# A change to a kernel

A Trainium2 kernel in Tile. Each change is traced through the code before it is run; then its result is given, and at the end why.

## The inputs

From the reference program:

~~~python
kernel_name = 'mk_adj_seq_d2_adj_512_3ed22e'
def setup_inputs(seed: int = 0):
    np.random.seed(seed)
    _w = jnp.asarray
    def _rec_inputs():
        import jax
        import jax.numpy as jnp
        _gk = jax.random.key(seed)
        x = 7.22e-05 + 1 * jax.random.normal(jax.random.fold_in(_gk, 1), (64, 256, 512), jnp.float32)
        _a = jax.random.bernoulli(jax.random.fold_in(_gk, 2), 0.03125, (64, 256, 256))
        _a = jnp.logical_or(_a, jnp.swapaxes(_a, -1, -2))
        _a = jnp.logical_or(_a, jnp.eye(256, dtype=bool))
        _af = _a.astype(jnp.float32)
        adj = _af
        return x, adj
    x, adj = _rec_inputs()
    def _L0_gnn_setup():
        import jax, jax.numpy as jnp
        import numpy as np
        BS, N, H = (8, 2048, 512)
        NEG_INF = -1000000000.0
        LEAKY_SLOPE = 0.01
        key = jax.random.key(seed)
        ks = jax.random.split(key, 8)
        feats = jax.random.normal(ks[0], (BS, N, H), dtype=jnp.float32)
        adj = jax.random.randint(ks[1], (BS, N, N), 0, 2).astype(jnp.float32)
        adj = jnp.maximum(adj, jnp.eye(N, dtype=jnp.float32)[None])
        s = 1.0 / np.sqrt(H)
        return {'feats': feats, 'adj_mat': adj, 'fc_w': jax.random.normal(ks[2], (H, H), dtype=jnp.float32) * s, 'fc_b': jax.random.normal(ks[3], (H,), dtype=jnp.float32) * s, 'q_w': jax.random.normal(ks[4], (1, H), dtype=jnp.float32) * s, 'q_b': jax.random.normal(ks[5], (1,), dtype=jnp.float32) * s, 'k_w': jax.random.normal(ks[6], (1, H), dtype=jnp.float32) * s, 'k_b': jax.random.normal(ks[7], (1,), dtype=jnp.float32) * s}
    _L0_gnn_all = _L0_gnn_setup()
    _L0_gnn_in = {k: v for k, v in _L0_gnn_all.items() if k in ('fc_w', 'fc_b', 'q_w', 'q_b', 'k_w', 'k_b', )}
    del _L0_gnn_all
    def _L1_gnn_setup():
        import jax, jax.numpy as jnp
        import numpy as np
        NUM_HEADS = 8
        EPS = 1e-09
        key = jax.random.key(seed)
        ks = jax.random.split(key, 8)
        B, N, D = (2, 2048, 512)
        s = 1.0 / np.sqrt(D)
        x = jax.random.normal(ks[0], (B, N, D), dtype=jnp.float32)
        adjacency = jax.random.uniform(ks[1], (B, N, N), dtype=jnp.float32)
        W_q = jax.random.normal(ks[2], (D, D), dtype=jnp.float32) * s
        W_k = jax.random.normal(ks[3], (D, D), dtype=jnp.float32) * s
        W_v = jax.random.normal(ks[4], (D, D), dtype=jnp.float32) * s
        b_q = jnp.zeros((D,), jnp.float32)
        b_k = jnp.zeros((D,), jnp.float32)
        b_v = jnp.zeros((D,), jnp.float32)
        w_g = jax.random.normal(ks[5], (2 * D,), dtype=jnp.float32) * (1.0 / np.sqrt(2 * D))
        b_g = jnp.zeros((), jnp.float32)
        return {'x': x, 'adjacency': adjacency, 'W_q': W_q, 'b_q': b_q, 'W_k': W_k, 'b_k': b_k, 'W_v': W_v, 'b_v': b_v, 'w_g': w_g, 'b_g': b_g}
    _L1_gnn_all = _L1_gnn_setup()
    _L1_gnn_in = {k: v for k, v in _L1_gnn_all.items() if k in ('W_q', 'b_q', 'W_k', 'b_k', 'W_v', 'b_v', 'w_g', 'b_g', )}
    del _L1_gnn_all
    return {
        "x": x,
        "adj": adj,
        "L0_gnn_fc_w": _L0_gnn_in["fc_w"],
        "L0_gnn_fc_b": _L0_gnn_in["fc_b"],
        "L0_gnn_q_w": _L0_gnn_in["q_w"],
        "L0_gnn_q_b": _L0_gnn_in["q_b"],
        "L0_gnn_k_w": _L0_gnn_in["k_w"],
        "L0_gnn_k_b": _L0_gnn_in["k_b"],
        "L1_gnn_W_q": _L1_gnn_in["W_q"],
        "L1_gnn_b_q": _L1_gnn_in["b_q"],
        "L1_gnn_W_k": _L1_gnn_in["W_k"],
        "L1_gnn_b_k": _L1_gnn_in["b_k"],
        "L1_gnn_W_v": _L1_gnn_in["W_v"],
        "L1_gnn_b_v": _L1_gnn_in["b_v"],
        "L1_gnn_w_g": _L1_gnn_in["w_g"],
        "L1_gnn_b_g": _L1_gnn_in["b_g"],
    }
~~~

## The kernel

This version passes the check below. Parts that the changes do not touch are left out, as marked.

~~~python
# ... lines 1 to 3 stand in the diff
from concourse import act_sets
from concourse import mybir
from concourse.bass import ts
from concourse.masks import make_identity
from concourse._compat import with_exitstack
F32 = mybir.dt.float32
I32 = mybir.dt.int32
AF = mybir.ActivationFunctionType
ALU = mybir.AluOpType
AX = mybir.AxisListType
ENGINES = {getattr(mybir.EngineType, e) for e in ("PE", "DVE", "Activation", "Pool", "SP")}
P = 128
# ... lines 16 to 18 left out
def kernel_body(
# ... lines 20 to 22 left out
    adj: bass.AP,
# ... lines 24 to 38 left out
):
    nc = tc.nc
    NB, N, D = x.shape
    NH = 8
    HD = D // NH
    B = 32
    RS = P // 4
    NC = D // P
    TPG = N // P
    GP = 2
    T = GP * TPG
    TOK = GP * N
    NG = NB // GP
    SCALE = 1.0 / HD**0.5
    HALF = D // 2
    xf = x.rearrange("b n d -> (b n) d")
    af = adj.rearrange("b n m -> (b n) m")
    of = out.rearrange("b n d -> (b n) d")
    const = ctx.enter_context(tc.tile_pool(name="const", bufs=1))
    both = [i for i, a in enumerate(act_sets.SETS) if a.name == "natural_log_exp_and_others"]
    nc.scalar.add_instruction(
        mybir.InstLoadActFuncSet(
            name=nc.get_next_instruction_name(), act_func_set_id=both[0], ins=[], outs=[]
        )
    )
    ident = const.tile([P, P], F32, tag="ident", name="ident")
    make_identity(nc, ident)
    eps = const.tile([P, 1], F32, tag="eps", name="eps")
    nc.gpsimd.memset(eps, 1e-9)
    def column(src, tag, pool=const, q=nc.sync):
# ... lines 69 to 71 left out
    def row(src, tag, pool=const):
        n = src.shape[0]
        t = pool.tile([P, n], F32, tag=tag, name=tag)
        nc.sync.dma_start(t, src.unsqueeze(0).to_broadcast([P, n]))
        return t
    def weights(src, tag, pool):
        t = pool.tile([P, NC, D], F32, tag=tag, name=tag)
        nc.sync.dma_start(t, src.rearrange("(c p) d -> p c d", p=P))
        return t
    def transposed_weights(w, pool, psum, copy):
        t = pool.tile([P, NC, D], F32, tag="fcT", name="fcT")
        for hc in range(NC):
            pt = psum.tile([P, 512], F32, tag="bank", name=f"pfc_{hc}")
            for oc in range(NC):
                nc.tensor.transpose(pt[:, ts(oc, P)], w[:, oc, ts(hc, P)], ident)
            copy(t[:, hc, :], pt)
        return t
# ... lines 89 to 97 stand in the diff
            one = main.enter_context(tc.tile_pool(name="one", bufs=1))
# ... lines 99 to 111 stand in the diff
                return psc.tile([P, 2, 512], F32, tag="pair", name=name)
            dram = main.enter_context(
                tc.tile_pool(name="dram", bufs=2, space=bass.MemoryType.DRAM)
            )
            drams = main.enter_context(
                tc.tile_pool(name="drams", bufs=4, space=bass.MemoryType.DRAM)
            )
            def load_adj(g):
                a_sb = one.tile([P, TPG, GP * N // B, B], F32, tag="adj", name=f"adj_{g}")
                src = af[ts(g, TOK), :].rearrange(
                    "(b r) (j q c) -> q r j b c", r=B, q=P // B, c=B
                )
                for q in range(P // B):
                    nc.sync.dma_start(a_sb[q * B : (q + 1) * B], src[q])
                return a_sb
            def load_x(g):
                x_sb = one.tile([P, T, D], F32, tag="x", name=f"x_{g}")
                nc.sync.dma_start(x_sb, xf[ts(g, TOK), :].rearrange("(t p) d -> p t d", p=P))
                return x_sb
            ones = const.tile([P, 2, RS], F32, tag="ones", name="ones")
# ... lines 132 to 137 stand in the diff
            def rows_of_chunks(vectors, name, tag):
                t = one.tile([NC * len(vectors), P], F32, tag=tag, name=name)
                for n, v in enumerate(vectors):
                    nc.sync.dma_start(t[n * NC : (n + 1) * NC, :], v.rearrange("(c p) -> c p", p=P))
                return t
            rows_0 = rows_of_chunks([q_w[0], k_w[0], fc_b], "rows_0", "sms")
            x_0 = load_x(0)
            rows_1 = rows_of_chunks([b_q, b_v], "rows_1", "sms1")
            qb = row(q_b, "qb")
            kb = row(k_b, "kb")
            adj_0 = load_adj(0)
            cols_0 = const.tile([P, 3 * NC], F32, tag="cols_0", name="cols_0")
            cols_1 = const.tile([P, 2 * NC], F32, tag="cols_1", name="cols_1")
            qw_col, kw_col, fcb_col = (cols_0[:, ts(n, NC)] for n in range(3))
            bq_col, bv_col = (cols_1[:, ts(n, NC)] for n in range(2))
            def columns(rows, cols, name):
                n = rows.shape[0]
                pt = bank(name)
                nc.tensor.transpose(pt[:, 0:n], rows, ident[0:n, 0:n])
                nc.vector.tensor_copy(cols, pt[:, 0:n])
            wq_sb = weights(W_q, "wq", wts)
            wk_sb = weights(W_k, "wk", wts)
            wv_sb = weights(W_v, "wv", wts)
            wgc_row = row(w_g[D : 2 * D], "wgc_row")
            def rows_of_x():
                pr = bank("rows_qk")[0:2, :]
# ... lines 164 to 168 left out
                rows = one.tile([2, D], F32, tag="junk", name="rows_qk_sb")
                nc.scalar.copy(rows, pr)
                return rows
            def spread_rows(rows):
                for n, dst in enumerate((wq_row, wk_row)):
                    pt = bank(f"row_{n}")
                    nc.tensor.matmul(
                        pt, lhsT=ident[0:2, n : n + 1].to_broadcast([2, P]), rhs=rows,
                        start=True, stop=True,
                    )
                    nc.scalar.copy(dst, pt)
            def constant():
                both = two.tile([P, NC], F32, tag="c", name="qk_col")
                part = two.tile([P, 2, T], F32, tag="kq", name="qk_fcb")
                nc.vector.tensor_tensor(both, qw_col, kw_col, ALU.add)
                nc.vector.tensor_tensor(both, both, fcb_col, ALU.mult)
                nc.vector.tensor_reduce(part[:, 0, 0:1], both, AX.X, ALU.add)
                pk = bank("pk")
                nc.tensor.matmul(
                    pk[:, 0:1], lhsT=part[:, 0, 0:1].to_broadcast([P, P]), rhs=ones[:, 0, 0:1],
                    start=True, stop=True,
                )
                return lambda: nc.vector.scalar_tensor_tensor(
                    kqc, pk[:, 0:1], qb, kb, ALU.add, ALU.add
                )
            def constants_of_projections():
                pc = bank("pc")[:, 0:HALF]
                for c in range(NC):
                    for n, (w, o) in enumerate(((wq_sb, 0), (wq_sb, 1), (wv_sb, 0), (wv_sb, 1))):
                        nc.tensor.matmul(
                            pc[ts(n, RS), :], lhsT=fcb_col[:, c : c + 1].to_broadcast([P, RS]),
                            rhs=w[:, c, o * HALF : (o + 1) * HALF],
# ... lines 201 to 207 stand in the diff
                    for m in range(2):
                        nc.tensor.transpose(pt[:, ts(m, P)], rows[:, ts(m, P)], ident)
                    cols = pt[:, 0 : 2 * P].rearrange("p (m n r) -> p n m r", m=2, r=RS)
                    for n, col in enumerate((bq_col, bq_col, bv_col, bv_col)):
                        half = col[:, ts(n % 2, 2)]
                        nc.vector.tensor_tensor(half, half, cols[:, n, :, 0], ALU.add)
                    nc.vector.tensor_tensor(bv_col, bv_col, fcb_col, ALU.add)
                return add
            def block(w, r, c):
                return w[:, 2 * r : 2 * r + 2, c * HALF : (c + 1) * HALF]
            def blocks_of_weights(w, name):
                a11, a12, a21, a22 = (block(w, f, o) for o, f in ((0, 0), (0, 1), (1, 0), (1, 1)))
                s = wts.tile([P, 3, 2, HALF], F32, tag=f"{name}_s", name=f"{name}_s")
                a_w[name] = {1: a11, 2: a12, 3: s[:, 2], 4: a22, 5: a21, 6: s[:, 0], 7: s[:, 1]}
                return [
                    lambda: nc.vector.tensor_tensor(s[:, 1], a11, a21, ALU.subtract),
                    lambda: nc.vector.tensor_tensor(a21, a21, a22, ALU.add),
# ... lines 225 to 227 left out
            def blocks_of_tokens(xT, name):
                b11, b12, b21, b22 = (block(xT, f, k) for f, k in ((0, 0), (0, 1), (1, 0), (1, 1)))
                s = one.tile([P, 4, 2, N], F32, tag="tb", name=name)
# ... lines 231 to 234 left out
            def blocks_of_x1(xp, name):
                def by_pieces(b):
                    return b.rearrange("p (a n m) -> p a n m", a=P // B, m=B)
                def by_chunks(b):
                    return b.rearrange("p (t c n) -> p c t n", t=TPG, c=2)
                def place(b):
                    return b.rearrange("p (n a m) -> p a n m", a=P // B, m=B)
                b11, b12, b21, b22 = (xp[:, f, k] for f, k in ((0, 0), (0, 1), (1, 0), (1, 1)))
                s = one.tile([P, 4, TPG * HALF], F32, tag="tb", name=name)
# ... lines 244 to 246 left out
                xc = one.tile([P, 3, TPG * HALF], F32, tag="xT", name=f"{name}_c")
# ... lines 248 to 251 left out
                def moving(b):
                    return b.rearrange("p (a t c m) -> p c t a m", a=P // B, t=TPG, m=B)
# ... lines 254 to 258 left out
            class Product:
                def __init__(self, name, a, b, out, rows, bias=None):
                    self.name, self.a, self.b, self.out = name, a, b, out
                    self.rows, self.bias = rows, bias
                def add(self, n, dst, start):
                    a, b = a_w[self.a][n], self.b[n]
                    l, r = (b, a) if self.rows else (a, b)
                    for m in range(2):
                        for k in range(2):
# ... lines 268 to 272 left out
                            nc.tensor.matmul(
                                o, lhsT=lk[:, ts(m, P)] if len(lk.shape) == 2 else lk[:, m], rhs=rk,
                                start=(start and m == 0 and k == 0), stop=(m == 1 and k == 1),
                                skip_group_check=True,
                            )
                def fresh(self, n):
                    dst = bank(f"{self.name}_{n}").rearrange("p (m k) -> p m k", m=2)
# ... lines 280 to 294 left out
                def sum(self, o, k, src, s):
                    nc.vector.tensor_tensor(self.out(o, k), src, s, ALU.add)
# ... lines 297 to 314 left out
                def p3(self):
                    self.add(3, self.r, False)
                    self.read(self.out(0, 1), self.r, 0)
                def p4(self):
                    self.add(4, self.r2, False)
                def sum_10(self):
                    self.sum(1, 0, self.r2, self.s2)
            class Mixed(Product):
# ... lines 323 to 332 left out
                def sum(self, o, k, src, s):
                    dst = self.out(o, k)
                    for m in range(2):
                        nc.vector.scalar_tensor_tensor(
                            dst[:, m], src[:, m], self.recip[:, TPG * k + m : TPG * k + m + 1],
                            s[:, m], ALU.mult, ALU.add,
                        )
                def p3(self):
# ... lines 341 to 343 left out
            def dot_rows(src, w_row, init, dst, name):
                junk = one.tile([P, D], F32, tag="junk", name=name)
                nc.vector.tensor_tensor_reduce(
                    out=junk, in0=src, in1=w_row, scale=1.0, scalar=init,
                    op0=ALU.mult, op1=ALU.add, accum_out=dst,
                )
            class Group:
                def __init__(self, g):
                    self.g = g
                    self.kq = two.tile([P, 2, T], F32, tag="kq", name=f"kq_{g}")
# ... lines 354 to 357 left out
                def dot_k(self, t):
                    dot_rows(
                        self.x[:, t, :], wk_row, kqc, self.kq[:, 0, t : t + 1], f"jk_{self.g}_{t}"
                    )
                def dot_q(self, t):
                    dot_rows(
                        self.x[:, t, :], wq_row, 0.0, self.kq[:, 1, t : t + 1], f"jq_{self.g}_{t}"
                    )
                def adjt(self):
                    g = self.g
                    self.am = two.tile([P, TPG, GP, N], F32, tag="am", name=f"am_{g}")
                    self.e0 = one.tile([P, TPG, GP, N], F32, tag="e0", name=f"e0_{g}")
                    flat = "p j g i -> p (j g i)"
                    am, e0 = self.am.rearrange(flat), self.e0.rearrange(flat)
                    nc.vector.transpose(am, self.a.rearrange("p j b c -> p (j b c)"))
                    nc.vector.tensor_scalar(e0, am, 1.0, 1e9, ALU.subtract, ALU.mult)
# ... lines 374 to 376 left out
                def queries(self):
                    pt = bank(f"qrow_{self.g}")
                    for t in range(T):
                        nc.tensor.transpose(
                            pt[:, ts(t, P)], self.kq[:, 1, t : t + 1].to_broadcast([P, P]),
                            ident,
                        )
                    self.qrow = one.tile([P, P, T], F32, tag="qrow", name=f"qrow_{self.g}")
                    nc.scalar.copy(self.qrow.rearrange("p n t -> p t n"), pt.rearrange("p (t n) -> p t n", t=T))
                def spread(self):
                    q = dram.tile([TOK], F32, tag="q", name=f"q_{self.g}")
                    nc.sync.dma_start(q.rearrange("(p t) -> p t", p=P), self.kq[:, 1, :])
                    self.qrow = one.tile([P, P, T], F32, tag="qrow", name=f"qrow_{self.g}")
                    nc.sync.dma_start(
                        self.qrow.rearrange("p n t -> p (n t)"),
                        q.unsqueeze(0).to_broadcast([P, TOK]),
                    )
                def weights(self, jc):
                    e = self.e0[:, jc].rearrange("p g i -> p (g i)")
                    for gr in range(GP):
                        t = gr * TPG + jc
                        eg = self.e0[:, jc, gr].rearrange("p (t n) -> p t n", t=TPG)
                        nc.vector.scalar_tensor_tensor(
                            eg, self.qrow[:, :, ts(gr, TPG)].rearrange("p n t -> p t n"),
                            self.kq[:, 0, t : t + 1], eg, ALU.add, ALU.add,
                        )
# ... lines 403 to 409 stand in the diff
                            nc.tensor.matmul(
                                sm[ts(t, RS), :], lhsT=ones[:, 0, :], rhs=self.e0[:, jc, gr, ts(ic, P)],
                                start=(jc == 0), stop=(jc == TPG - 1), tile_position=(0, t * RS),
                            )
                    self.sms = one.tile([P, P], F32, tag="sms", name=f"sms_{self.g}")
                    nc.scalar.copy(self.sms, sm)
                def recip(self):
                    pt = bank(f"rc_{self.g}")[:, 0:P]
                    nc.tensor.transpose(pt, self.sms, ident)
                    nc.vector.reciprocal(
                        recip0[:, self.g, :], pt.rearrange("p (t r) -> p t r", t=T)[:, :, 0]
                    )
                def mix(self, c):
                    g = self.g
                    if c == 0:
                        def of_tokens(src):
                            return lambda o, k: src[
                                :, TPG * k : TPG * (k + 1), o * HALF : (o + 1) * HALF
                            ]
                        self.yT = one.tile([P, NC, TOK], F32, tag="xT", name=f"yT_{g}")
# ... lines 430 to 433 left out
                    y = bank(f"y_{g}_{c}")
                    for gr in range(GP):
                        for j in range(TPG):
                            nc.tensor.matmul(
                                y[:, ts(gr, N)], lhsT=self.x[:, gr * TPG + j, ts(c, P)],
                                rhs=self.e0[:, j, gr, :],
                                start=(gr == 0 and j == 0), stop=(gr == GP - 1 and j == TPG - 1),
                                skip_group_check=True,
                            )
                    nc.scalar.copy(self.yT[:, c, :], y)
                def features_first(self):
                    g = self.g
                    xT = one.tile([P, NC, TOK], F32, tag="qT", name=f"xT_{g}")
                    fp = one.tile([P, T, D], F32, tag="v", name=f"fp_{g}")
                    for t in range(T):
                        pt = bank(f"xTp_{g}_{t}")
                        for c in range(NC):
                            nc.tensor.transpose(pt[:, ts(c, P)], self.x[:, t, ts(c, P)], ident)
# ... lines 452 to 456 left out
                    fcT = transposed_weights(fc_nat, wts, ps, nc.scalar.copy)
                    for t in range(T):
                        self.dot_q(t)
                    def product(t):
                        pp = bank(f"fp_{g}_{t}")
# ... lines 462 to 522 left out
                def send(self, o, k):
                    x1 = self.x[:, TPG * k : TPG * (k + 1), o * HALF : (o + 1) * HALF]
                    xt = two.tile([P, TPG * HALF], F32, tag="xt", name=f"xt_{self.g}_{o}{k}")
# ... lines 526 to 533 left out
                def fetch(self, o, k, queue=nc.sync):
                    src = self.d[o, k].rearrange("(a r) (q n) -> q r a n", r=B, q=P // B)
                    dst = self.x1T[:, o, k].rearrange("(q r) (a n) -> q r a n", r=B, a=P // B)
# ... lines 537 to 554 left out
                def residual(self, gr):
# ... lines 556 to 565 left out
                def turn_residual(self, gr):
                    if gr == 0:
                        self.xb = {}
                    self.xb[gr] = two.tile([P, NC * N], F32, tag="xb", name=f"xb_{self.g}_{gr}")
                    nc.vector.transpose(self.xb[gr], self.xv.rearrange("p c i -> p (c i)"))
                def scores(self, u):
                    g, (gr, hg) = self.g, divmod(u, 2)
                    if u == 0:
                        self.e, self.esum, self.oTs, self.sms1 = {}, {}, {}, {}
                    for jc in range(TPG):
                        t = gr * TPG + jc
                        sc = pair(f"sc_{g}_{u}_{jc}").rearrange("p a (b i) -> p a b i", b=2)
                        for pr in range(2):
                            for par in range(2):
                                rows = slice(par * HD, (par + 1) * HD)
                                nc.tensor.matmul(
                                    sc[:, par, pr, :],
                                    lhsT=self.kT[rows, 2 * hg + pr, ts(t, P)],
                                    rhs=self.qT[rows, 2 * hg + pr, ts(gr, N)],
# ... lines 585 to 587 left out
                        if g == NG - 1 and u == 3:
                            if jc == 0:
                                last = one.tile([P, 2, 2, 2, N], F32, tag="x", name="e_last")
                            e = last[:, jc]
                        else:
                            e = six.tile([P, 2, 2, N], F32, tag="e", name=f"e_{g}_{u}_{jc}")
                        nc.scalar.activation(e, sc, AF.Exp, bias=self.c[:, t : t + 1], scale=SCALE)
                        self.e[u, jc] = e
                def factor(self, u, jc):
                    ef = self.e[u, jc].rearrange("p a b i -> p (a b) i")
                    nc.vector.tensor_tensor(
                        ef, ef,
                        self.am[:, jc, u // 2, :].unsqueeze(1).to_broadcast([P, 4, N]), ALU.mult,
                    )
                def both(self, u):
                    self.esum[u] = two.tile([P, 2, 2, N], F32, tag="es", name=f"es_{self.g}_{u}")
                    nc.vector.tensor_tensor(self.esum[u], self.e[u, 0], self.e[u, 1], ALU.add)
                def attend(self, gr):
                    g = self.g
                    self.oTs[gr] = one.tile([P, 2, 512], F32, tag="oTs", name=f"oTs_{g}_{gr}")
                    for hg in range(2):
                        po = bank(f"oT_{g}_{gr}_{hg}")
                        oT = po.rearrange("p (r i) -> p r i", r=2)
                        for pr in range(2):
                            for jc in range(TPG):
                                for par in range(2):
                                    h = 4 * hg + 2 * pr + par
                                    nc.tensor.matmul(
                                        oT[par * HD : (par + 1) * HD, pr, :],
                                        lhsT=self.v[:, gr * TPG + jc, ts(h, HD)],
                                        rhs=self.e[2 * gr + hg, jc][:, par, pr, :],
                                        start=(jc == 0),
# ... lines 620 to 625 stand in the diff
                    for hg in range(2):
                        for n in range(4):
                            nc.tensor.matmul(
                                sm[ts(n, RS), :], lhsT=ones[:, hg, :],
                                rhs=self.esum[2 * gr + hg][:, n // 2, n % 2, :],
# ... lines 631 to 637 stand in the diff
                    sm = bank(f"sm_{g}_{gr}")[:, 0:N]
                    for hg in range(2):
                        for jc in range(TPG):
                            for n in range(4):
                                nc.tensor.matmul(
                                    sm[ts(n, RS), :], lhsT=ones[:, hg, :],
                                    rhs=self.e[2 * gr + hg, jc][:, n // 2, n % 2, :],
# ... lines 645 to 651 stand in the diff
                    self.osb = two.tile([P, NC * N], F32, tag="osb", name=f"osb_{g}_{gr}")
# ... lines 653 to 681 stand in the diff
                    self.osb = two.tile([P, NC * N], F32, tag="osb", name=f"osb_{g}_{gr}")
                    for hg in range(2):
                        o = self.osb[:, ts(hg, 512)]
                        blocks = o.rearrange("p (m c) -> p m c", c=B)
# ... lines 686 to 692 stand in the diff
                        nc.vector.tensor_tensor(o, o, self.xb[gr][:, ts(hg, 512)], ALU.add)
                    self.store(gr, 2 * (nc.sync, nc.scalar) if gr else 4 * (nc.sync,))
                def store(self, gr, queues=4 * (nc.sync,)):
                    dst = of[ts(self.g * GP + gr, N), :].rearrange(
                        "(b r) (n q c) -> q r n b c", r=B, q=P // B, c=B
                    )
                    src = self.osb.rearrange("p (n b c) -> p n b c", n=NC, c=B)
# ... lines 700 to 706 stand in the diff
                                      "p g a h b -> p (g a h b)"), n0, n0 + n1)):
                    nc.vector.tensor_scalar(ok[:, a:b], src, R_LOW, None, ALU.is_ge)
                    nc.vector.scalar_tensor_tensor(
                        ok[:, a:b], src, R_HIGH, ok[:, a:b], ALU.is_le, ALU.mult
                    )
                okp = const.tile([P, 1], F32, tag=f"okp_{name}", name=f"okp_{name}")
                nc.vector.tensor_reduce(okp, ok, AX.X, ALU.min)
                if "all" in checked:
                    nc.vector.tensor_tensor(okp, okp, checked["all"], ALU.min)
                checked["all"] = okp
# ... lines 717 to 741 stand in the diff
                pk = bank("pok")
                nc.tensor.transpose(pk[0:1, 0:P], checked["all"], ident)
                def flag_ready():
                    oks = one.tile([1, 2], F32, tag="oks", name="oks")
# ... lines 746 to 752 stand in the diff
                        for piece in pieces.split():
                            name, *args = piece.split(":")
                            if group is None:
                                continue
                            target = group
                            if "." in name:
                                part, name = name.split(".")
                                target = getattr(group, part)
                            getattr(target, name)(*map(int, args))
                    return issue
                D, A, F, X = of(d), of(a), of(f), of(n)
                X("load_adj")
                if a is not None:
                    attention_and_layer_0(D, A, F, X, check)
                else:
                    f.features_first()
# ... lines 769 to 779 stand in the diff
                X("dot_k:0 dot_k:1")
                F("pk.sum_11")
# ... lines 782 to 788 stand in the diff
                    F("ratios_t:0 ratios_r:0 factor:2:0 factor:2:1 pv.p3 pv.p4 factor:3:0 pv.sum_10")
                    F("factor:3:1 attend:0 finish:0 sums_of_e:1 attend:1")
                    F("ratios_t:1 ratios_r:1 finish:1")
                    check_ranges()()
                    return
                X("add_eps")
                F("pv.p2 pv.p6")
# ... lines 796 to 801 stand in the diff
                warm = bank("warm")
                for n in range(6):
                    nc.tensor.matmul(warm[:, 0:P], lhsT=ident, rhs=ident, start=True, stop=True)
                columns(rows_0, cols_0, "cols_0")
                rows_qk = rows_of_x()
                k_constant = constant()
                d, a, a_w = None, None, {}
                for g in range(NG):
                    n = Group(g + 1) if g + 1 < NG else None
                    def check():
                        if d is not None and (d.g % NR == NR - 1 or d.g == NG - NR // 2 - 1):
                            in_range(d.g // NR * NR, d.g + 1, f"{d.g}")
                    step(d, a, f, n, check)
                    d, a, f = a, f, n
    def general(pool):
        w = dict(
            fcb_row=row(fc_b, "fcb_row", pool), bv_row=row(b_v, "bv_row", pool),
            wga_row=row(w_g[0:D], "wga_row", pool), wgc_row=row(w_g[D : 2 * D], "gwgc_row", pool),
# ... lines 820 to 826 left out
        with tc.tile_pool(name="gwps", bufs=2, space=bass.MemoryType.PSUM) as wps:
            fcT = transposed_weights(fc_nat, pool, wps, nc.vector.tensor_copy)
        with tc.For_i(0, NG, 1) as g, ExitStack() as stack:
            one = stack.enter_context(tc.tile_pool(name="gone", bufs=1))
            ps = stack.enter_context(
                tc.tile_pool(name="gps", bufs=4, space=bass.MemoryType.PSUM)
            )
            def bank(name):
                return ps.tile([P, 512], F32, tag="gbank", name=name)
            def tile_of(shape, name):
                return one.tile([P, *shape], F32, tag=name, name=name)
            tok = bass.ds(g * TOK, TOK)
            x_sb = tile_of([T, D], "gx")
            nc.sync.dma_start(x_sb, xf[tok, :].rearrange("(t p) d -> p t d", p=P))
            a_sb = tile_of([T, N], "ga")
            nc.sync.dma_start(a_sb, af[tok, :].rearrange("(t p) m -> p t m", p=P))
            def transposed(src, name):
                dst = tile_of([NC, TOK], name)
                for c in range(NC):
                    pt = bank(f"{name}p{c}")
                    for t in range(T):
                        nc.tensor.transpose(pt[:, ts(t, P)], src[:, t, ts(c, P)], ident)
                    nc.vector.tensor_copy(dst[:, c, :], pt)
                return dst
            def product(dst, lhsT, rhs):
                for c in range(NC):
                    nc.tensor.matmul(
                        dst, lhsT=lhsT(c), rhs=rhs(c), start=(c == 0), stop=(c == NC - 1)
                    )
            def dots(src, w_row, init, name):
                dst = tile_of([T], name)
                for t in range(T):
                    junk = tile_of([D], "gjunk")
# ... lines 860 to 864 left out
            def as_row(col, name):
# ... lines 866 to 870 left out
                dst = tile_of([TOK], name)
# ... lines 872 to 882 left out
            e0 = tile_of([T, N], "ge0")
            sm = tile_of([T], "gsm")
# ... lines 885 to 919 left out
            bm = tile_of([T, N], "gbm")
            nc.scalar.activation(bm, a_sb, AF.Ln, bias=eps)
            for t in range(T):
                nc.vector.scalar_tensor_tensor(
                    bm[:, t, :], crow[:, ts(t // TPG, N)], acol[:, t : t + 1], bm[:, t, :],
                    ALU.add, ALU.add,
# ... lines 926 to 928 left out
            for dst, wt, b, s in (
                (qT, w["wq_sb"], w["bq_col"], SCALE), (kT, w["wk_sb"], w["bk_col"], 1.0)
            ):
                for dc in range(NC):
                    pp = bank(f"gpp{dc}")
                    product(pp, lambda c: wt[:, c, ts(dc, P)], lambda c: x1T[:, c, :])
                    nc.vector.tensor_scalar(
                        dst[:, dc, :], pp, b[:, dc : dc + 1], s, ALU.add, ALU.mult
                    )
            v = tile_of([T, D], "gv")
            for t in range(T):
                pp = bank(f"gpv{t}")
                product(pp, lambda c: x1T[:, c, ts(t, P)], lambda c: w["wv_sb"][:, c, :])
                nc.vector.tensor_tensor(v[:, t, :], pp, w["bv_row"], ALU.add)
            og = tile_of([T, D], "gog")
            for t in range(T):
                j0 = (t // TPG) * TPG
                for h in range(NH):
                    rows = slice((h % 2) * HD, (h % 2 + 1) * HD)
                    sc = bank(f"gsc{t}_{h}")
                    nc.tensor.matmul(
                        sc[:, 0:N], lhsT=qT[rows, h // 2, ts(t, P)],
                        rhs=kT[rows, h // 2, j0 * P : j0 * P + N], start=True, stop=True,
                    )
                    e = tile_of([N], "ge")
                    nc.vector.tensor_tensor(e, sc[:, 0:N], bm[:, t, :], ALU.add)
                    s1 = tile_of([1], "gs1")
                    softmax(e, s1)
                    nc.vector.reciprocal(s1, s1)
                    pt = bank(f"get{t}_{h}")
                    for j in range(TPG):
                        nc.tensor.transpose(pt[:, ts(j, P)], e[:, ts(j, P)], ident)
                    eT = tile_of([N], "geT")
                    nc.vector.tensor_copy(eT, pt[:, 0:N])
                    o = bank(f"go{t}_{h}")
                    for j in range(TPG):
                        nc.tensor.matmul(
                            o[:, 0:HD], lhsT=eT[:, ts(j, P)], rhs=v[:, j0 + j, ts(h, HD)],
                            start=(j == 0), stop=(j == TPG - 1),
                        )
                    nc.vector.scalar_tensor_tensor(
                        og[:, t, ts(h, HD)], o[:, 0:HD], s1, x1[:, t, ts(h, HD)],
                        ALU.mult, ALU.add,
# ... lines 972 to 978 stand in the diff
        with tc.tile_pool(name="gw", bufs=1) as pool:
            general(pool)
_INS = [
    "x", "adj",
    "L0_gnn_fc_w", "L0_gnn_fc_b", "L0_gnn_q_w", "L0_gnn_q_b", "L0_gnn_k_w", "L0_gnn_k_b",
    "L1_gnn_W_q", "L1_gnn_b_q", "L1_gnn_W_k", "L1_gnn_b_k", "L1_gnn_W_v", "L1_gnn_b_v",
    "L1_gnn_w_g", "L1_gnn_b_g",
]
_OUTS = [((64, 256, 512), "float32")]
def kernel(**inputs):
    import numpy as _np
    import concourse.bacc as _bacc
    import concourse.tile as _tile
    from concourse import mybir as _mybir
    from concourse.bass_utils import run_bass_kernel_spmd as _run
    nc = _bacc.Bacc("TRN2", target_bir_lowering=False, num_devices=1)
    arrays, args = {}, []
    for name in _INS:
# ... lines 997 to 1000 left out
        args.append(nc.dram_tensor(f"in_{name}_dram", a.shape, _mybir.dt.from_np(a.dtype), kind="ExternalInput").ap())
    for i, (shape, dtype) in enumerate(_OUTS):
        dt = _mybir.dt.from_np(_np.dtype(dtype))
        args.append(nc.dram_tensor(f"out_{i}_dram", shape, dt, kind="ExternalOutput").ap())
# ... lines 1005 to 1009 left out
~~~

## The check

Each version is built for the chip and then run in the instruction-level simulator with its race detector on. The run must end, and the outputs must be finite and agree with the reference within bounds. A version can fail by a data race, a semaphore race, a deadlock, NaN or inf, wrong values, a read of memory that it has not written, or a refusal by the build. The simulator fills memory that was never written with NaN and refuses most reads of bytes that still belong to an earlier tile. Tile gives a tile its slot at its first write; tiles of one tag take their slots in the order in which the code first writes them, while other ready work may be reordered; a deadlock over slots is found when the kernel is built.

## Change 1, to the kernel above

~~~diff
--- before.py
+++ after.py
@@ -1,3 +1,4 @@
+REG={}
 from contextlib import ExitStack
 import concourse.bass as bass
 import concourse.tile as tile
@@ -89,9 +90,9 @@
     wk_row = const.tile([P, D], F32, tag="wk_row", name="wk_row")
     wq_row = const.tile([P, D], F32, tag="wq_row", name="wq_row")
     kqc = const.tile([P, 1], F32, tag="kqc", name="kqc")
-    NR = 8
+    NR = 4
     recip0 = const.tile([P, NG, T], F32, tag="recip0", name="recip0")
-    recip1 = const.tile([P, NR, GP, 2, N // B], F32, tag="recip1", name="recip1")
+    recip1 = const.tile([P, NR, GP, NC, N // B], F32, tag="recip1", name="recip1")
     def fast():
         main = ExitStack()
         with main:
@@ -99,13 +100,28 @@
             wts = main.enter_context(tc.tile_pool(name="wts", bufs=1))
             two = main.enter_context(tc.tile_pool(name="two", bufs=2))
             four = main.enter_context(tc.tile_pool(name="four", bufs=4))
-            six = main.enter_context(tc.tile_pool(name="six", bufs=6))
+            six = main.enter_context(tc.tile_pool(name="six", bufs=5))
+            for _n,_p in (("const",const),("one",one),("two",two),("four",four),("wts",wts)):
+                def mk(_p=_p,_n=_n,_o=_p.tile,_d={}):
+                    _d={}
+                    def t(shape,dt,tag=None,name=None,**k):
+                        import numpy as np
+                        sz=int(np.prod(shape[1:]))*4
+                        _d[tag]=max(_d.get(tag,0),sz)
+                        t.d=_d
+                        REG[_n]=_d
+                        return _o(shape,dt,tag=tag,name=name,**k)
+                    return t
+                try:
+                    _p.tile=mk()
+                except Exception as e: print("x",e)
             ps = main.enter_context(
                 tc.tile_pool(name="ps", bufs=4, space=bass.MemoryType.PSUM)
             )
             psc = main.enter_context(
                 tc.tile_pool(name="psc", bufs=2, space=bass.MemoryType.PSUM)
             )
+            TOT={}
             def bank(name):
                 return ps.tile([P, 512], F32, tag="bank", name=name)
             def pair(name):
@@ -132,6 +148,11 @@
             nc.gpsimd.memset(ones, 0.0)
             for n in range(2):
                 nc.gpsimd.memset(ones[:, n, n : n + 1], 1.0)
+            every = const.tile([P, HD], F32, tag="every", name="every")
+            for q in range(P // B):
+                for n in range(HD // B):
+                    rows = slice(q * B, (q + 1) * B)
+                    nc.gpsimd.tensor_copy(every[rows, ts(n, B)], ident[rows, rows])
             fc_nat = one.tile([P, T, D], F32, tag="xT", name="fc_nat")
             for c in range(NC):
                 nc.scalar.dma_start(fc_nat[:, c, :], fc_w[ts(c, P), :])
@@ -201,7 +222,7 @@
                             start=(c == 0), stop=(c == NC - 1), tile_position=(0, n * RS),
                             skip_group_check=True,
                         )
-                rows = one.tile([P, HALF], F32, tag="st", name="pc_rows")
+                rows = two.tile([P, HALF], F32, tag="xt", name="pc_rows")
                 nc.scalar.copy(rows, pc)
                 def add():
                     pt = bank("pct")
@@ -403,7 +424,8 @@
                     nc.vector.scalar_tensor_tensor(e, e, 0.01, e, ALU.mult, ALU.max)
                     nc.scalar.activation(e, e, AF.Exp)
                 def sums(self):
-                    sm = bank(f"sm0_{self.g}")[:, 0:P]
+                    sm0["bank"] = bank(f"sm0_{self.g}")
+                    sm = sm0["bank"][:, 0:P]
                     for jc in range(TPG):
                         for t in range(T):
                             gr, ic = divmod(t, TPG)
@@ -620,6 +642,32 @@
                                         stop=(jc == TPG - 1),
                                     )
                         nc.scalar.copy(self.oTs[gr][:, hg, :], po)
+                def parts(self, u):
+                    g, (gr, hg), nb = self.g, divmod(u, 2), NC * N // B
+                    if hg == 0:
+                        self.part = two.tile([P, 2, nb], F32, tag="part", name=f"part_{g}_{gr}")
+                    turned = one.tile([P, NC * N], F32, tag="qrow", name=f"est_{g}_{u}")
+                    nc.vector.transpose(turned, self.esum[u].rearrange("p a b i -> p (a b i)"))
+                    nc.vector.tensor_reduce(
+                        self.part[:, hg, :], turned.rearrange("p (m c) -> p m c", c=B),
+                        AX.X, ALU.add,
+                    )
+                def totals(self, gr, dst):
+                    half = NC * N // B // 2
+                    for par in range(2):
+                        nc.tensor.matmul(
+                            dst[par * HD : (par + 1) * HD, :].rearrange("p (a m) -> p a m", a=2),
+                            lhsT=every, rhs=self.part[:, :, par * half : (par + 1) * half],
+                            start=True, stop=True, skip_group_check=True,
+                        )
+                    self.tot = dst
+                def totals_1(self):
+                    self.totals(1, sm0["bank"][:, P : P + NC * N // B])
+                def totals_0(self):
+                    self.totals(0, bank(f"tot_{self.g}_0")[:, 0 : NC * N // B])
+                def ratios(self, gr):
+                    self.rs = recip1[:, self.g % NR, gr]
+                    nc.vector.reciprocal(self.rs.rearrange("p m b -> p (m b)"), self.tot)
                 def sums_1(self, gr):
                     g = self.g
                     sm = bank(f"sm_{g}_{gr}")[:, 0:N]
@@ -631,7 +679,7 @@
                                 start=(hg == 0), stop=(hg == 1), tile_position=(0, n * RS),
                                 skip_group_check=True,
                             )
-                    self.sms1[gr] = one.tile([P, N], F32, tag="sms1", name=f"sms1_{g}_{gr}")
+                    self.sms1[gr] = two.tile([P, N], F32, tag="xt", name=f"sms1_{g}_{gr}")
                     nc.scalar.copy(self.sms1[gr], sm)
                 def sums_of_e(self, gr):
                     g = self.g
@@ -645,7 +693,7 @@
                                     start=(hg == 0 and jc == 0), stop=(hg == 1 and jc == TPG - 1),
                                     tile_position=(0, n * RS), skip_group_check=True,
                                 )
-                    self.sms1[gr] = one.tile([P, N], F32, tag="sms1", name=f"sms1_{g}_{gr}")
+                    self.sms1[gr] = two.tile([P, N], F32, tag="xt", name=f"sms1_{g}_{gr}")
                     nc.scalar.copy(self.sms1[gr], sm)
                 def turn(self, gr):
                     g = self.g
@@ -653,29 +701,29 @@
                     nc.vector.transpose(self.osb, self.oTs[gr].rearrange("p a i -> p (a i)"))
                 def ratios_r(self, gr):
                     g, nb = self.g, N // B
-                    rc = recip1[:, g % NR, gr]
+                    rc = two.tile([P, 2, nb], F32, tag="rc", name=f"rc_{g}_{gr}")
                     nc.vector.reciprocal(rc, self.st.rearrange("p (b c) -> p c b", c=B)[:, 0:2, :])
-                    rs = two.tile([P, 2, 2, nb], F32, tag="rs", name=f"rs_{g}_{gr}")
+                    rs = recip1[:, g % NR, gr].rearrange("p (h n) b -> p h n b", h=2)
                     nc.vector.tensor_copy(rs, rc.unsqueeze(2).to_broadcast([P, 2, 2, nb]))
                     for q in range(4):
                         m = q ^ 1
                         nc.vector.tensor_copy(
                             rs[q * B : (q + 1) * B, :, m % 2, :], rc[m * B : (m + 1) * B]
                         )
-                    self.rs = rs
+                    self.rs = recip1[:, g % NR, gr]
                 def divide(self, gr):
                     nb, rs = N // B, self.rs
                     blocks = self.osb.rearrange("p (m c) -> p m c", c=B)
                     nc.vector.tensor_tensor(
                         blocks, blocks,
-                        rs.rearrange("p a n b -> p (a n b)").unsqueeze(2).to_broadcast(
+                        rs.rearrange("p m b -> p (m b)").unsqueeze(2).to_broadcast(
                             [P, NC * nb, B]
                         ), ALU.mult,
                     )
                 def complete(self, gr):
                     nc.vector.tensor_tensor(self.osb, self.osb, self.xb[gr], ALU.add)
                 def ratios_t(self, gr):
-                    self.st = one.tile([P, N], F32, tag="st", name=f"st_{self.g}_{gr}")
+                    self.st = one.tile([P, N], F32, tag="sms1", name=f"st_{self.g}_{gr}")
                     nc.vector.transpose(self.st, self.sms1[gr])
                 def finish(self, gr):
                     g, nb = self.g, N // B
@@ -686,7 +734,7 @@
                         nc.vector.transpose(o, self.oTs[gr][:, hg, :])
                         nc.vector.tensor_tensor(
                             blocks, blocks,
-                            self.rs[:, hg].rearrange("p n b -> p (n b)").unsqueeze(2).to_broadcast(
+                            self.rs[:, ts(hg, 2)].rearrange("p n b -> p (n b)").unsqueeze(2).to_broadcast(
                                 [P, 2 * nb, B]
                             ), ALU.mult,
                         )
@@ -700,7 +748,7 @@
                     for q in range(P // B):
                         queues[q].dma_start(dst[q], src[q * B : (q + 1) * B])
             def in_range(lo, hi, name):
-                n0, n1 = (hi - lo) * T, (hi - lo) * T * NH
+                n0, n1 = (hi - lo) * T, (hi - lo) * GP * NC * N // B
                 ok = one.tile([P, n0 + n1], F32, tag="junk", name=f"ok_{name}")
                 for src, a, b in ((recip0[:, lo:hi].rearrange("p g t -> p (g t)"), 0, n0),
                                   (recip1[:, lo % NR : lo % NR + hi - lo].rearrange(
@@ -717,25 +765,26 @@
             def attention_and_layer_0(D, A, F, X, check):
                 A("pv.sum_11 scores:0")
                 F("sums")
-                A("scores:1 pv.p3 pv.p4 factor:0:0 factor:0:1 both:0 factor:1:0 pv.sum_10")
-                A("factor:1:1 both:1")
-                D("ratios_r:1")
+                D("totals_1")
+                A("scores:1 pv.p3 pv.p4 factor:0:0 factor:0:1")
+                D("ratios:1")
+                A("both:0 factor:1:0 pv.sum_10 factor:1:1 both:1")
                 check()
                 F("mix:0 mix:1 ysum:0 recip")
                 D("divide:1")
-                A("residual:1")
+                A("parts:0 residual:1")
                 F("mix:2 mix:3 ysum:1 ysum:2 ysum:3")
                 D("complete:1 store:1")
                 F("pf.p1 pf.keep_1 pf.p2 pf.p6 pf.sum_00 begin send:0:0 fetch:0:0")
-                A("turn_residual:1")
+                A("turn_residual:1 parts:1")
                 F("pf.p7 pf.p5")
-                A("scores:2 attend:0 sums_1:0 scores:3 factor:2:0 factor:2:1")
+                A("scores:2 attend:0 totals_0 scores:3 factor:2:0 factor:2:1")
                 F("pf.sum_11 send:1:1 fetch:1:1")
-                A("both:2 turn:0 ratios_t:0 factor:3:0")
+                A("ratios:0 turn:0 factor:3:0")
                 F("pf.p3 pf.sum_01 send:0:1 fetch:0:1")
-                A("factor:3:1 both:3")
+                A("factor:3:1")
                 F("pq.p1 pq.keep_1 pf.p4 pf.sum_10 send:1:0 fetch:1:0")
-                A("attend:1 sums_1:1 ratios_r:0 divide:0")
+                A("attend:1 both:2 both:3")
                 F("pk.p1 pk.keep_1")
             def check_ranges():
                 in_range(NG - NR // 2, NG, "last")
@@ -746,7 +795,7 @@
                     nc.vector.tensor_reduce(oks[:, 0:1], pk[0:1, 0:P], AX.X, ALU.min)
                     nc.vector.tensor_copy(flag, oks[:, 0:1])
                 return flag_ready
-            checked = {}
+            checked, sm0 = {}, {}
             def step(d, a, f, n, check):
                 def of(group):
                     def issue(pieces):
@@ -769,11 +818,12 @@
                     F("pq.p1 pq.keep_1 pk.p1 pk.keep_1")
                 F("xsum:0 xsum:1 xsum:2 pq.p6 keys:2 keys:3 keys:0 keys:1")
                 X("load_x")
-                A("complete:0 store:0")
+                A("divide:0 complete:0 store:0")
                 F("pq.p7 xsum:3")
-                A("turn:1 ratios_t:1")
+                A("turn:1")
                 F("pq.p2 pq.sum_00 pq.p5 pk.p2 pq.sum_11 copy:0 pq.p3 copy:1 copy:2 pk.sum_00 pq.p4")
                 X("dot_q:0")
+                A("parts:2")
                 F("pq.sum_10")
                 X("dot_q:1 dot_q:2 dot_q:3 spread adjt")
                 F("pk.p6 pk.p7 pk.p5 residual:0")
@@ -782,7 +832,10 @@
                 X("dot_k:2 dot_k:3")
                 F("turn_residual:0 pv.p1 pv.keep_1 pk.p3 pk.p4 pk.sum_10")
                 if n is None:
-                    A("ratios_r:1 divide:1 complete:1 store:1")
+                    A("parts:3")
+                    if a is not None:
+                        a.totals(1, bank("tot_last")[:, 0 : NC * N // B])
+                    A("ratios:1 divide:1 complete:1 store:1")
                     F("residual:1 turn_residual:1")
                     F("pv.p2 scores:0 pv.p6 pv.sum_00 factor:0:0 factor:0:1 scores:1 both:0 pv.p7")
                     F("factor:1:0 factor:1:1 both:1 scores:2 pv.p5 sums_1:0 scores:3 pv.sum_11")
@@ -796,6 +849,7 @@
                 X("weights:0")
                 F("pv.sum_00 pv.p7 pv.p5")
                 X("weights:1")
+                A("parts:3")
             with tc.manual_schedule(engines=ENGINES):
                 f = Group(0)
                 f.x, f.a = x_0, adj_0
@@ -972,7 +1026,7 @@
                     )
             nc.sync.dma_start(of[tok, :].rearrange("(t p) d -> p t d", p=P), og)
     flag = const.tile([1, 1], I32, tag="flag", name="flag")
-    fast()
+    fast(); print("POOLS",{k:(sum(v.values()),v) for k,v in REG.items()})
     fine = nc.values_load(flag[0:1, 0:1], min_val=0, max_val=1,
                           skip_runtime_bounds_check_because="it is a product of comparisons")
     with tc.If(fine == 0):
~~~

### Trace

1. Hunks in order, with NC=4, N=256, B=32, T=4, GP=2, HD=64, NG=32.
- `REG`, the wrappers on `.tile`, `TOT` and the final `print`: host-side size logging.
- `NR` 8 to 4; `recip1` becomes [P,4,2,4,8].
- Pool `six` (tag "e") goes from 6 to 5 slots.
- New const `every` [P,64], written by eight GpSimd copies from `ident`.
- `pc_rows` moves to `two`/"xt".
- `sums` keeps its bank in `sm0["bank"]`.
- New `parts` (tags "part", "qrow"), `totals`, `totals_0`, `totals_1`, `ratios`.
- `sms1` moves to `two`/"xt"; `st` moves to `one`/"sms1".
- `ratios_r` writes `rs` into `recip1`, with `rc` in `two`/"rc"; `divide` and `finish` take the new view.
- `in_range` gets a new `n1`.
- The schedule is reordered, and a tail `tot_last` is added.

2. Wrappers. They pass `tag`, `name` and `**k` through. Every printed call gives tag and name by keyword, so allocation is the same, and a refused assignment lands in `except`.

3. Space per partition. `recip1` was 8·2·2·8·4 = 1024 B and is 4·2·4·8·4 = 1024 B. "e" loses 4096 B and "st" (1024 B) goes. Added: `every` 256 B, "part" 2×256 B, and "rc" 2×64 B in place of "rs". "xt" is already 2·256·4 = 2048 B. "qrow" grows from 128·4·4 = 2048 B to 4096 B. The net is a saving of about 2.3 KiB.

4. `every`. The copies set `every[p, 32n+c]` to 1 where p%32 = c. Source and destination have the same partitions, both in SBUF, which GpSimd may access, and all 128×64 elements are written. The loop rebinds `n`, `q`, `rows` in `fast`; printed helpers use their own locals. Tile orders these reads after `make_identity`.

5. Values in `parts` and `totals`. `esum[u]` is [key p, par, pr, query i]. The Trainium skill (VectorE: DVE Perf Modes) says the DVE transposes 32×32 blocks only. So `turned[32q+r, 32m+c] = esum[32q+c, 32m+r]`, and the reduce over c gives `part[32q+r, hg, m]` with m = par·16 + pr·8 + b, for query 32b+r. `totals` takes `half` = 16 columns for par, on both hg, and sums over q through `every`. `dst[64par+32n+r, hg·16+pr·8+b]` is then the sum for head 4hg+2pr+par. In `attend`, `oT` holds that head on partitions 64par to 64par+63, column pr·256+i. After `turn`, block m of `osb` is hg·16+pr·8+b with the query's r on the partition. The two layouts agree, and `rs` flattened to 32 columns fits `[P, NC*nb, B]`.

6. Does `totals_1` damage the layer-0 sums in the shared bank? It writes columns 128 to 159 with `start=True`, issued after all eight matmuls of `sums`. The Trainium skill (PSUM — Partial Sum Buffer) says matmuls complete in program order and that a first matmul clears bits, not data. The sums in columns 0 to 127 are finished and stay readable by `nc.scalar.copy(self.sms, sm)`. The two par matmuls write quadrants 0-1 and 2-3, each with its own start. The ScalarE copy, the matmuls and the reciprocal in `ratios:1` touch one bank of one tile, and Tile serializes such pairs between engines. All 128×32 elements read by `ratios` were written.

7. Presence of `sm0["bank"]`. `d` exists from g=2, and `F("sums")` precedes `D("totals_1")` in the same call. The bank now lives until `ratios:1`. In between come `pv.p3`/`pv.p4`, which add into existing `r`, `r2`, and `scores:1`, which uses `psc`. `ratios:1` stands before `mix:0` to `mix:3`, so the slot's return does not wait for them.

8. Slots of "e", five now. Per group the order is e00, e01, e10, e11, e20, e21, e30, e31. `scores:2` writes e20 into the fifth slot. e21 then needs a release of e00, whose last reader is `attend:0`, issued after `scores:2`. Is there a cycle? The Exp for e21 waits on ScalarE for the hg=0 matmuls of `attend:0`. Those follow the `scores:2` matmuls on TensorE, which take both "pair" slots, freed by the Exps of `scores:1`. They need a bank for `po`, `factor:0:*` and a free path, not the Exp of e21. The `oTs` copy queues behind that Exp and runs once it does. The bank for hg=0 depends on how many banks `pf.p7 pf.p5` hold; those lines are left out. The releasing copies and sums of earlier banks were issued before `scores:2`, except `pf.sum_11`. The passing version already needed `attend:0` banks before `pf.sum_11`.

9. `totals_0` takes one bank where `sums_1:0` did. Its reader `ratios:0` on VectorE comes after `factor:2:0 factor:2:1`, `pf.sum_11`. Those factors need e20 and e21, which do not need that bank. `scores:3` needs two e slots: with e21 in e00's slot, e01 and e10 are freed by `attend:0`. Next trip, e00 and e01 find e11's slot and the group-2 slots freed by `attend:1 both:2`. In the tail for g=31, `scores:2` needs e21 before `attend:0` is issued, with `pv.p5 sums_1:0 scores:3` between on TensorE.

10. The tail, traced. Live there: e00, e01, e10, e11, e20 fill five slots; `e_last` uses tag "x". The Exp of e21 waits for e00, read by `attend:0`. Printed order: `scores:2 pv.p5 sums_1:0 scores:3 pv.sum_11`, then `ratios_t:0 ratios_r:0 factor:2:0 factor:2:1 pv.p3 pv.p4 factor:3:0 pv.sum_10`, then `factor:3:1 attend:0`. `scores:3` jc=0 takes the pair freed by the Exp of e20. jc=1 needs the pair held by sc_2_1, released only by the Exp of e21. So on TensorE the `scores:3` jc=1 matmuls wait for the Exp of e21, which waits for `attend:0`, whose matmuls are issued after `scores:3`. With six slots the group's first six tiles fitted, which explains `e_last` for u=3 alone. The Trainium skill (TensorE: Matmul & The Clock Gate) states that matmuls start in program order.

11. Could reordering break it? The code runs under `tc.manual_schedule(engines=ENGINES)`, which covers all five engines. Were `attend:0` hoisted, it still reads `self.v`, completed by `pv.p3` and `pv.sum_10`. `pv.sum_10` is on VectorE after `factor:2:1`, which needs e21. With the issue order kept, this may be a second cycle.

12. Remaining places. "es" has two slots: `both:2`, `both:3` follow `parts:0`, `parts:1`. "qrow": est0, est1, est2, `spread`, `weights`, est3 alternate, each read before the next write. `in_range`: `n1` = 4·64 = 256, equal to the slice of `recip1`; checks at d.g = 3, 7, …, 27 and 29, the last one covering 30 to 31 in slots 2 to 3. `check()` follows `ratios:1` and precedes A's `ratios:0`. In `ratios_r` the slice is overwritten through `rs` before `finish` reads it.

13. Weighing. Values, PSUM use and space close. The five-slot "e" pool survives the steady trips but forms a cycle for the last group: Exp e21, `attend:0`, `scores:3`, pair slot. It follows from the printed order, and slot deadlocks are found at build, before any run. The forecast is a deadlock.

Verdict before the run: it deadlocks (chance of passing: 7 in 100).

### Result

The version deadlocked.

~~~text
DeadlockException: Deadlock detected!
Tile e_31_2_1_15596 (needed by I-15597, InstActivation from kernel.py::616) is waiting for a slot of tag 'e' of pool 'six' (bufs=5); all of that tag's slots are held by e_31_0_0_15541, e_31_0_1_15548, e_31_1_0_15564, e_31_1_1_15571, e_31_2_0_15589.
Tile sc_31_3_1_15622 (needed by I-15623, InstMatmult from kernel.py::603) is waiting for a slot of tag 'pair' of pool 'psc' (bufs=2); all of that tag's slots are held by sc_31_2_1_15591, sc_31_3_0_15615.
If the tiles on a line above must be live at the same time, raise bufs= for their tag or give some of them another tag.
  line 1059, in kernel: with _tile.TileContext(nc) as tc:
~~~

## Trying a fix

Step 10 found this cycle: e_31_2_1 lacks a slot behind the five tiles e_31_0_0 to e_31_2_0 of `bufs=5`, while sc_31_3_1 waits on sc_31_2_1. One more 4096-byte place is needed; tag "adj" has it, likely idle since group 31's `adjt`.

~~~diff
--- before.py
+++ after.py
@@ -612,4 +612,6 @@
                                 last = one.tile([P, 2, 2, 2, N], F32, tag="x", name="e_last")
                             e = last[:, jc]
+                        elif g == NG - 1 and u == 2 and jc == 1:
+                            e = one.tile([P, 2, 2, N], F32, tag="adj", name="e_last_2")
                         else:
                             e = six.tile([P, 2, 2, N], F32, tag="e", name=f"e_{g}_{u}_{jc}")
~~~

The last group then takes five "e" slots, one "adj" slot and `e_last`, so the Exp of sc_31_2_1 no longer waits for `attend:0`. The adjacency tile and the new tile both take 4096 bytes, so the space total stays. The risks are an unseen later use of tag "adj" and a fault in the rest of the tail, or a space or race fault that the deadlock hid. The printed order supports a pass. Chance of passing: 82 in 100.

The patched version passed the check.

The run confirms the forecast: with e_31_2_1 on tag "adj" the cycle is gone, and no second fault shows; the patched version was not run on a chip. The "likely idle" of the cause rested on left-out lines. The patch cures the fault and keeps `bufs=5`. It gives up no printed overlap, since no later group loads "adj". Returning pool `six` to `bufs=6` would take 4096 bytes, and whether those bytes fit beside the added tiles is not shown.

## Why change 1 failed

The deciding rule comes from the statement of the check and the message: a tile gets its slot at its first write, and waits while earlier tiles of its tag hold every slot. Before the change, `bufs=6` protected the same tail order: units 0 to 2 need 3·2 = 6 tiles, and u=3 goes to `e_last` on tag "x". In steady trips six tiles are also written before `attend:0`, but `attend:0` directly follows `scores:2`, so no matmul that waits for the Exp of e21 stands before it, and five slots suffice there.

On a chip. The build stops while the instructions are being ordered, so no program exists and nothing reaches a chip.

The trace in hindsight. Step 10 decided it. Two side remarks are wrong, and neither touches the verdict. Step 8 names `pf.sum_11` as the one exception among the releases of earlier banks, but `pf.p4`, likely the printed `p4`, adds into the existing bank `r2` after `scores:2`, and `sum_10` reads `r2` later still; `pf.p3` may be that of `Mixed`, whose lines are left out. Step 12 reads as if the check at d.g = 29 covered groups 30 to 31; it covers 28 to 29 in slots 0 to 1, and groups 30 to 31 are covered by `in_range(NG - NR // 2, NG, "last")` in `check_ranges`. Step 8 also left open how many banks `pf.p7 pf.p5` hold; the pass shows that the banks suffice. The second cycle of step 11, through `factor:2:1` and `pv.sum_10`, rests on left-out lines: the matmuls of `attend:0` that release e00 are those of `hg` 0, which read only columns 0 to 255 of `self.v`, and where `pv.sum_10` writes is not printed. That cycle also needs e21 to lack a slot, so the patched version cannot have it. The patched version keeps the "qrow" sharing of step 12 and the shared bank of step 6, and it passed with both.

To carry over. When `bufs` of a tag is lowered under a manual schedule, count the tiles of that tag written before the first releasing reader in the tail of the last group as well as in the steady trip, since the tail issues them in another order. Where the tiles outnumber the slots, see whether the releasing reader is queued behind work that waits for the tile without a slot; then there is a cycle.
